# A change to a kernel

A Trainium2 kernel in Tile. Each change is traced through the code before it is run; then its result is given, and at the end why.

## The inputs

From the reference program:

~~~python
kernel_name = 'mk_conv_seq_d2_conv_nhwc96_6575f0'
~~~

The reference program's inputs, by name, type and shape:

~~~text
x: float32 [4, 128, 96, 96]
L0_conv_g_w: float32 [64, 128]
L0_conv_g_b: float32 [64]
L0_conv_theta_w: float32 [64, 128]
L0_conv_theta_b: float32 [64]
L0_conv_phi_w: float32 [64, 128]
L0_conv_phi_b: float32 [64]
L0_conv_W_w: float32 [128, 64]
L0_conv_W_b: float32 [128]
L0_conv_bn_gamma: float32 [128]
L0_conv_bn_beta: float32 [128]
L0_conv_bn_mean: float32 [128]
L0_conv_bn_var: float32 [128]
L1_conv_g_w: float32 [64, 128]
L1_conv_g_b: float32 [64]
L1_conv_theta_w: float32 [64, 128]
L1_conv_theta_b: float32 [64]
L1_conv_phi_w: float32 [64, 128]
L1_conv_phi_b: float32 [64]
L1_conv_W_w: float32 [128, 64]
L1_conv_W_b: float32 [128]
L1_conv_bn_gamma: float32 [128]
L1_conv_bn_beta: float32 [128]
L1_conv_bn_mean: float32 [128]
L1_conv_bn_var: float32 [128]
~~~

## The kernel

This version passes the check below. Parts that the changes do not touch are left out, as marked.

~~~python
from contextlib import ExitStack
import concourse.bass as bass
import concourse.tile as tile
from concourse import mybir
from concourse.bass import ts
from concourse.masks import make_identity
from concourse._compat import with_exitstack
F32 = mybir.dt.float32
I32 = mybir.dt.int32
AF = mybir.ActivationFunctionType
ALU = mybir.AluOpType
AX = mybir.AxisListType
PSUM = bass.MemoryType.PSUM
P = 128
B, C, CI, H, W = 4, 128, 64, 96, 96
HW = H * W
NK = (H // 2) * (W // 2)
QT = 512
NQ = HW // QT
KT = 128
NKT = NK // KT
GT = 6
CC = 4 * W
MC = 384
NMC = NK // MC
BN_EPS = 1e-5
PARAMS = ["g_w", "g_b", "theta_w", "theta_b", "phi_w", "phi_b", "W_w", "W_b",
          "bn_gamma", "bn_beta", "bn_mean", "bn_var"]
PT = 2 * QT
NP = HW // PT
KB = 2
NB = NKT // KB
FIRST = 6
KEYS = (15, 17, 31)
THETAS = 5
TURNS, HALVES, INVERT = (8, 4), (12, 2), (13, 6)
NORM, PROJECT = (1, 10), (3, 12)
SQ = 32
EXPS = 7
WARM = (5, 3)
CYCLE = 2 * NB
ORDER = ((0, 0), (1, 0), (0, 1), (2, 0), (1, 1), (3, 0), (2, 1), (3, 1))
SHIFT = 35.0
SUM_MIN, SUM_MAX = 1e-20, 1e30
@with_exitstack
def shifted_blocks(ctx: ExitStack, tc: tile.TileContext, x: bass.AP, layers, out: bass.AP, flag):
    nc = tc.nc
    const = ctx.enter_context(tc.tile_pool(name="const", bufs=1))
    prep = ctx.enter_context(tc.tile_pool(name="prep", bufs=1))
    xp = ctx.enter_context(tc.tile_pool(name="xp", bufs=3))
    kvp = ctx.enter_context(tc.tile_pool(name="kvp", bufs=2))
    work = ctx.enter_context(tc.tile_pool(name="work", bufs=2))
    ps_sc = ctx.enter_context(tc.tile_pool(name="ps_sc", bufs=2, space=PSUM))
    ps_av = ctx.enter_context(tc.tile_pool(name="ps_av", bufs=1, space=PSUM))
    ps_misc = ctx.enter_context(tc.tile_pool(name="ps_misc", bufs=2, space=PSUM))
# ... lines 56 to 58 left out
    ident = const.tile([P, P], F32, name="ident")
    make_identity(nc, ident)
    eps = const.tile([P, 1], F32, name="eps")
    nc.vector.memset(eps, BN_EPS)
    nshift = const.tile([P, 1], F32, name="nshift")
    nc.vector.memset(nshift, -SHIFT)
    ones = const.tile([P, CI], F32, name="ones")
    nc.vector.memset(ones, 1.0)
    notes = const.tile([P, len(ORDER) * NP + 1, 2], F32, name="notes")
    nc.vector.memset(notes, 0.0)
    limits = const.tile([P, 2], F32, name="limits")
    for i, limit in enumerate((SUM_MAX, 1.0 / SUM_MIN)):
        nc.vector.memset(limits[:, i : i + 1], limit)
    def load_x(b, n=6):
        xt = xp.tile([C, HW], F32, tag="x", name=f"x_{b}")
        src = x[b].rearrange("c h w -> c (h w)")
        for i in range(n):
            nc.sync.dma_start(out=xt[:, ts(i, HW // n)], in_=src[:, ts(i, HW // n)])
        return xt
    def as_row(src):
        return src.rearrange("(o c) -> o c", o=1)
    def transposed(src, rows, cols, name, ps=None):
        if ps is None:
            ps = ps_misc.tile([P, QT], F32, tag="misc", name=f"{name}_ps")
        nc.tensor.transpose(ps[:cols, :rows], src, ident[:rows, :rows])
        t = const.tile([cols, rows], F32, name=name)
        nc.vector.tensor_copy(t, ps[:cols, :rows])
        return t
    def turned(dst, src):
        squares = [(i, j) for i in range(src.shape[0] // SQ) for j in range(src.shape[1] // SQ)]
        def step(some):
            for i, j in some:
                nc.vector.transpose(dst[ts(j, SQ), ts(i, SQ)], src[ts(i, SQ), ts(j, SQ)])
        return [lambda n=n: step(squares[n : n + 4]) for n in range(0, len(squares), 4)]
    class Layer:
        def __init__(self, l, p):
            self.l, self.p, self.col = l, p, {}
        def load_gphi(self, engines):
            self.gphi_nat = prep.tile([2 * CI, C], F32, name=f"gphi_nat_{self.l}")
            for i, key in enumerate(("g", "phi")):
                engines[i].dma_start(out=self.gphi_nat[ts(i, CI), :], in_=self.p[f"{key}_w"])
        def load_theta(self, engine):
            self.theta_nat = prep.tile([CI, C], F32, name=f"theta_nat_{self.l}")
            engine.dma_start(out=self.theta_nat, in_=self.p["theta_w"])
        def load_W(self, engine):
            self.W_nat = prep.tile([C, CI], F32, name=f"W_nat_{self.l}")
            engine.dma_start(out=self.W_nat, in_=self.p["W_w"])
            self.g_b = prep.tile([C, CI], F32, name=f"g_b_{self.l}")
            engine.dma_start(out=self.g_b, in_=self.p["g_b"].partition_broadcast(C))
        def make_std(self):
            self.std = prep.tile([C, 1], F32, name=f"std_{self.l}")
            nc.scalar.activation(self.std, self.col["bn_var"], AF.Sqrt, bias=eps)
        def make_gphi(self):
            self.gphi = transposed(self.gphi_nat, 2 * CI, C, f"gphiT_{self.l}")
        def make_theta(self, ps=None):
            self.theta = transposed(self.theta_nat, CI, C, f"thetaT_{self.l}", ps=ps)
        def make_scale(self):
            nc.vector.reciprocal(self.inv, self.std)
            nc.vector.tensor_mul(self.inv, self.inv, self.col["bn_gamma"])
            nc.vector.tensor_scalar(self.W_bn, self.W_nat, self.inv, None, ALU.mult)
        def steps_gphi(self):
            self.gphi = const.tile([C, 2 * CI], F32, name=f"gphiT_{self.l}")
            return turned(self.gphi, self.gphi_nat)
        def steps_theta(self):
            self.theta = const.tile([C, CI], F32, name=f"thetaT_{self.l}")
            return turned(self.theta, self.theta_nat)
        def steps_W(self):
            self.W = const.tile([2 * CI, C], F32, name=f"WT_{self.l}")
            self.W_bn = prep.tile([C, CI], F32, name=f"W_bn_{self.l}")
            self.inv = prep.tile([C, 1], F32, name=f"inv_{self.l}")
            twice = lambda: nc.scalar.copy(self.W[CI:, :], self.W[:CI, :])
            return [self.make_scale] + turned(self.W[:CI, :], self.W_bn) + [twice, self.make_shift]
        def make_shift(self):
            nc.vector.tensor_mul(self.g_b, self.g_b, self.W_bn)
            through = prep.tile([C, 1], F32, name=f"through_{self.l}")
            nc.vector.tensor_reduce(through, self.g_b, AX.X, ALU.add)
            shift = const.tile([C, 1], F32, name=f"shift_{self.l}")
            nc.vector.tensor_sub(shift, self.col["W_b"], self.col["bn_mean"])
            nc.vector.scalar_tensor_tensor(
                shift, shift, self.inv, self.col["bn_beta"], op0=ALU.mult, op1=ALU.add
            )
            nc.vector.tensor_add(shift, shift, through)
            self.shift = shift
    def columns(wanted, name, engine):
        rows = prep.tile([SQ, C], F32, name=f"rows_{name}")
# ... lines 144 to 148 left out
        def make(ps=None):
            if ps is None:
                cols = const.tile([C, SQ], F32, name=f"cols_{name}")
                for step in turned(cols, rows):
                    step()
            else:
                cols = transposed(rows[: len(wanted), :], len(wanted), C, f"cols_{name}", ps=ps)
            for i, (w, key) in enumerate(wanted):
                w.col[key] = cols[:, i : i + 1]
        return make
    def two_banks(name):
        return [ps_misc.tile([P, QT], F32, tag="misc", name=f"{name}_{i}") for i in range(2)]
    def crosswise(part, take):
        def half(step):
            for c in range(2):
                for i in range(2):
                    out, lhsT, rhs = part(i, ts(i ^ step, CI), c)
                    nc.tensor.matmul(out, lhsT=lhsT, rhs=rhs, start=step == 0, stop=step == 1)
        return (lambda: half(0)), (lambda: half(1)), take
    class Block:
        def __init__(self, xt, w, store, name):
            self.xt, self.w, self.store, self.name = xt, w, store, name
        def begin_keys(self):
            name = self.name
            self.gphi = kvp.tile([P, NK], F32, tag="gphi", name=f"gphi_{name}", bufs=1)
            self.phi = kvp.tile([P, NK], F32, tag="phi", name=f"phi_{name}")
            self.gT = kvp.tile([P, NKT, CI], F32, tag="gT", name=f"gT_{name}")
            self.centre = kvp.tile([P, 1], F32, tag="centre", name=f"centre_{name}")
        def chunk(self, k, rows):
            first, height, left, width = ((0, 8, 0, 64), (8, 8, 0, 64), (0, 16, 64, 32))[k % 3]
            first += k // 3 * 16
            pixels = self.xt[rows, :].rearrange("p (h w) -> p h w", w=W)
            return pixels[:, first : first + height, left : left + width]
        def pool(self, k, ps):
            w = self.chunk(k, slice(0, CI)).shape[2] // 2
            nc.vector.tensor_reduce(
                self.gphi[:, ts(k, KT)].rearrange("p (h w) -> p h w", w=w),
                ps.rearrange("p (h a w b) -> p h w a b", a=2, b=2, w=w),
                AX.XY,
                ALU.max,
            )
        def products(self, k, ps, upper=True, lower=True):
            pixels = self.chunk(k, slice(0, P))
            n = pixels.shape[1] // 2
            some = slice(0 if upper else n, 2 * n if lower else n)
            cols = slice(0 if upper else QT // 2, QT if lower else QT // 2)
            for c in range(2):
                nc.tensor.matmul(
                    ps[ts(c, CI), cols], lhsT=self.w.gphi[:, ts(c, CI)],
                    rhs=pixels[:, some, :], start=True, stop=True,
                )
        def banks(self, j):
            if j % 2 == 0:
                return two_banks(f"gphi_ps_{self.name}_{j}")
            ps = ps_sc.tile([P, PT], F32, tag="sc", name=f"gphi_ps_{self.name}_{j}")
            return [ps[:, ts(i, QT)] for i in range(2)]
        def pooled(self, j):
            pss = self.banks(j)
            for step in (self.products, self.pool):
                for i in range(2):
                    step(j * KB + i, pss[i])
        def pooled_first(self, between):
            pss = self.banks(0) + self.banks(1)
            self.products(0, pss[0])
            self.products(2, pss[2], lower=False)
            between()
            self.pool(0, pss[0])
            self.products(1, pss[1])
            self.pool(1, pss[1])
            self.products(2, pss[2], upper=False)
            self.products(3, pss[3])
            return pss[2:]
        def chunks(self, j):
            pss = two_banks(f"gphi_ps_{self.name}_{j}")
            def part(i, rows, c):
                return (
                    pss[i][ts(c, CI), :], self.w.gphi[rows, ts(c, CI)],
                    self.chunk(j * KB + i, rows),
                )
            def take():
                for i in range(2):
                    self.pool(j * KB + i, pss[i])
            return crosswise(part, take)
        def centring(self, n):
            centre, gphi = self.centre, self.gphi
            nc.vector.tensor_reduce(centre[CI:, :], gphi[CI:, : n * KT], AX.X, ALU.add)
            nc.vector.tensor_scalar(
                centre[CI:, :], centre[CI:, :], -1.0 / (n * KT), None, ALU.mult
            )
        def centred(self, keys):
            nc.scalar.activation(
                self.phi[CI:, keys], self.gphi[CI:, keys], AF.Identity, bias=self.centre[CI:, :]
            )
        def copied(self, keys):
            nc.scalar.copy(self.phi[:CI, keys], self.phi[CI:, keys])
        def batch(self, j):
            self.centred(ts(j, KB * KT))
            self.copied(ts(j, KB * KT))
        def square(self, i, k):
            tiles = ts(i, GT)
            g = self.gphi[:CI, :].rearrange("p (t k) -> p t k", k=KT)
            for c in range(CI // 32):
                nc.vector.transpose(
                    self.gT[ts(k, 32), tiles, ts(c, 32)], g[ts(c, 32), tiles, ts(k, 32)]
                )
    class Pair:
        def __init__(self, blk, p, number):
            self.blk, self.p, self.number = blk, p, number
            self.name = f"{blk.name}_{p}"
            self.es = {}
            self.last = number == len(ORDER) * NP - 1
        def theta(self, ps):
            for h in range(2):
                nc.tensor.matmul(
                    ps[ts(h, CI), :], lhsT=self.blk.w.theta,
                    rhs=self.blk.xt[:, ts(2 * self.p + h, QT)], start=True, stop=True,
                )
        def theta_alone(self):
            pss = two_banks(f"theta_ps_{self.name}")
            def make():
                for c in range(2):
                    for r in range(2):
                        nc.tensor.matmul(
                            pss[r][ts(c, CI), :], lhsT=self.blk.w.theta[ts(r, CI), :],
                            rhs=self.blk.xt[ts(r, CI), ts(2 * self.p + c, QT)],
                            start=True, stop=True,
                        )
            def take():
                self.take_theta(pss[0])
                nc.vector.tensor_add(self.th, self.th, pss[1])
            return make, take
        def take_theta(self, ps):
            self.th = work.tile([P, QT], F32, tag="theta", name=f"theta_{self.name}", bufs=3)
            nc.scalar.activation(self.th, ps, AF.Identity, bias=self.blk.w.col["theta_b"])
        def scores(self, k):
            ps = ps_sc.tile([P, PT], F32, tag="sc", name=f"sc_{self.name}_{k}")
            for c in range(2):
                for h in range(2):
                    nc.tensor.matmul(
                        ps[ts(c, CI), ts(h, QT)],
                        lhsT=self.blk.phi[ts(h, CI), ts(2 * k + c, CI)],
                        rhs=self.th[ts(h, CI), :], start=True, stop=True,
                    )
            e = work.tile([P, PT], F32, tag="exp", name=f"exp_{self.name}_{k}", bufs=EXPS)
            nc.scalar.activation(e, ps, AF.Exp, bias=nshift)
            self.es[k] = e
        def add_up(self, k):
            e = self.es[k]
            if k == 1:
                self.sum = work.tile([P, PT], F32, tag="sum", name=f"sum_{self.name}")
                nc.vector.tensor_add(self.sum, self.es[0], e)
            elif k > 1 and not (self.last and k == NKT - 1):
                nc.vector.tensor_add(self.sum, self.sum, e)
        def values(self, k):
            if k == 0:
                self.av = ps_av.tile([P, PT], F32, tag="av", name=f"av_{self.name}")
# ... lines 305 to 312 left out
            if k == NKT - 1 and not self.last:
                self.halves = work.tile([P, PT], F32, tag="halves", name=f"halves_{self.name}")
                nc.scalar.copy(self.halves, self.av)
        def last_denominators(self):
            n = QT // 2
            self.rc, dens = self.sum[:, :QT], []
            for i in range(2):
                den = ps_sc.tile([P, PT], F32, tag="sc", name=f"den_last_ps_{i}")[:, :n]
                for part in (self.sum, self.es[NKT - 1]):
                    for h in range(2):
                        nc.tensor.matmul(
                            den[ts(h, CI), :], lhsT=ones,
                            rhs=part[:, h * QT + i * n : h * QT + (i + 1) * n],
                            start=part is self.sum, stop=part is not self.sum,
                        )
                dens.append(den)
            for i in (0, 1):
                for k in range(n // P):
                    nc.vector.reciprocal(
                        self.rc[:, ts(i * n // P + k, P)], dens[i][:, ts(k, P)]
                    )
                if i == 0:
                    self.sum_up(dens[1], 0, 1)
            self.sum_up(dens[0], 0, 0)
            for i in range(2):
                self.sum_up(self.rc[:, ts(i, n)], 1, i)
        def sum_up(self, src, what, i):
            n = self.number + i
            nc.scalar.activation(
                self.th[:, : src.shape[1]], src, AF.Identity, accum_out=notes[:, n, what : what + 1]
            )
        def turn(self, h):
            if h == 0:
                self.turned = work.tile(
                    [P, QT], F32, tag="turned", name=f"turned_{self.name}"
                )
                self.parts = work.tile(
                    [P, SQ], F32, tag="parts", name=f"parts_{self.name}", bufs=1
                )
            nc.vector.transpose(self.turned, self.sum[:, ts(h, QT)])
            nc.vector.tensor_reduce(
                self.parts[:, ts(h, QT // SQ)],
                self.turned.rearrange("p (b k) -> p b k", k=SQ), AX.X, ALU.add,
            )
        def invert(self):
            four = work.tile(
                [SQ, P // SQ, SQ], F32, tag="four", name=f"four_{self.name}", bufs=1
            )
            both = work.tile([SQ, 2, SQ], F32, tag="both", name=f"both_{self.name}", bufs=1)
# ... lines 362 to 369 left out
            n = QT // SQ
            for h in range(2):
                row = self.turned[h * CI : h * CI + 1, :]
                nc.sync.dma_start(
                    out=row.rearrange("o (b k) -> o b k", k=SQ), in_=both[ts(h, n), 1, :]
                )
            for h in range(2):
                row = self.turned[h * CI : h * CI + 1, :]
                nc.sync.dma_start(
                    out=self.rc[ts(h, CI), :],
                    in_=row.unsqueeze(1).to_broadcast([1, CI, QT]),
                )
        def add_halves(self):
            self.y = self.halves[:, :QT]
            nc.vector.tensor_add(self.y, self.y, self.halves[:, QT:])
        def normalise(self):
            nc.vector.tensor_mul(self.y, self.y, self.rc)
        def multiply(self):
            self.pss = two_banks(f"W_ps_{self.name}")
            for c in range(2):
                for h in range(2):
                    nc.tensor.matmul(
                        self.pss[h][ts(c, CI), :], lhsT=self.blk.w.W[ts(h, CI), ts(c, CI)],
                        rhs=self.y[ts(h, CI), :], start=True, stop=True,
                    )
        def add(self):
            cols = ts(self.p, PT)
            here = self.blk.xt[:, cols]
# ... lines 398 to 414 left out
        def finish(self, check, result):
            n = QT // 2
            good = check()
            y = work.tile([P, PT], F32, tag="halves", name=f"halves_{self.name}")
# ... lines 419 to 422 left out
            last = ps_sc.tile([P, PT], F32, tag="sc", name=f"W_ps_{self.name}")
# ... lines 424 to 435 left out
            both = slice(2 * self.p * QT, 2 * (self.p + 1) * QT)
            def part(full, i):
                return full.rearrange("p (h i n) -> p h i n", h=2, i=2)[:, :, i, :]
            for i in range(2):
# ... lines 440 to 445 left out
                nc.sync.dma_start(out=part(self.blk.store[:, both], i), in_=here)
    def thetas(both):
        pss = two_banks(f"theta_ps_{both[0].name}")
        def part(i, rows, c):
            pair = both[i]
            return (
                pss[i][ts(c, CI), :], pair.blk.w.theta[rows, :],
                pair.blk.xt[rows, ts(2 * pair.p + c, QT)],
            )
        def take():
            for i in range(2):
                both[i].take_theta(pss[i])
        return crosswise(part, take)
    ws = [Layer(l, p) for l, p in enumerate(layers)]
# ... lines 460 to 467 left out
    other_cols = columns(
        [(w, key) for w in ws for key in rest] + [(ws[1], "theta_b")], "other", nc.sync
    )
    ws[0].load_W(nc.sync)
    ws[1].load_gphi((nc.sync, nc.sync))
    ws[1].load_theta(nc.sync)
    ws[1].load_W(nc.sync)
    blocks = []
    for b, l in ORDER:
        store = out[b].rearrange("c h w -> c (h w)") if l else None
        blocks.append(Block(None, ws[l], store, f"{b}_{l}"))
    def begin(n):
        blocks[n].xt = xs[ORDER[n][0]]
        blocks[n].begin_keys()
    pairs = [Pair(blk, p, n * NP + p) for n, blk in enumerate(blocks) for p in range(NP)]
    total = len(pairs) * NB
    warm = ps_av.tile([P, PT], F32, tag="av", name="warm_ps")
    def busy(n):
        for i in range(n):
            nc.tensor.matmul(warm[:, :P], lhsT=ident, rhs=ident, start=True, stop=True)
    begin(0)
    b0 = blocks[0]
    busy(WARM[0])
# ... lines 491 to 495 left out
    for j in range(1, FIRST):
# ... lines 497 to 502 left out
        if j == 3:
            th = ps_sc.tile([P, PT], F32, tag="sc", name="theta_ps_0")[:, :QT]
# ... lines 505 to 515 left out
    after = {8: [other_cols]}
    for i, step in enumerate(ws[0].steps_W()):
        after[10 + i] = [step]
    steps = ws[1].steps_gphi() + ws[1].steps_theta() + ws[1].steps_W()
    for i, step in enumerate(steps):
        after[CYCLE + i // 3 * CYCLE + (2, 7, 11)[i % 3]] = [step]
    keys = {2 * j: (0, FIRST + j) for j in range(NB - FIRST)}
    squares = {k: [(1, k)] for k in range(4)} | {5: [(2, k) for k in range(4)]}
    spreads, centres = {}, {}
    for n in range(1, len(blocks)):
        cycle = (n - 1) * NP * NB // CYCLE * CYCLE
        for j in range(NB):
            t = cycle + KEYS[j % len(KEYS)] + j // len(KEYS) * CYCLE
            keys[t] = (n, j)
            if j == 0:
                centres[t + 2] = blocks[n]
            if j % len(KEYS) == len(KEYS) - 1:
                spreads[t + 2] = (blocks[n], j // len(KEYS))
# ... lines 534 to 540 left out
    for t in range(total + 1):
        q, s = 2 * (t // CYCLE), t % CYCLE
        even, odd = pairs[q : q + 2] if t < total else (None, None)
        first, second, take = None, *pending
        pending = (None, None)
        if t in keys:
            n, i = keys[t]
            if n and i == 0:
                begin(n)
            first, *pending = blocks[n].chunks(i)
        elif t < total and s == (THETAS if q else THETAS + 1):
# ... lines 552 to 557 left out
        elif gone and s in PROJECT:
# ... lines 559 to 566 left out
        for i in range(KB):
            if t < total:
                pairs[now].scores(j * KB + i)
# ... lines 570 to 573 left out
        for i in range(KB):
            if t < total:
                pairs[now].add_up(j * KB + i)
            if i == 0 and take:
# ... lines 578 to 604 left out
        if t in centres:
            centres[t].centring(KB)
        for i, k in squares.get(t, []):
            b0.square(i, k)
        for k in range(KT // 32):
            if t - k in spreads:
                blk, i = spreads[t - k]
                if k == 0:
                    blk.centred(ts(i, GT * KT))
                if k == 1:
                    blk.copied(ts(i, GT * KT))
                blk.square(i, k)
        for step in after.pop(t, []):
            step()
    assert not after
    good = const.tile([P, 2], F32, name="good")
    def check():
        ps = ps_sc.tile([P, PT], F32, tag="sc", name="good_ps")[:1, :1]
        nc.vector.tensor_reduce(good, notes.rearrange("p n w -> p w n"), AX.X, ALU.add)
        nc.vector.tensor_tensor(good, good, limits, op=ALU.is_le)
        for i in range(2):
            nc.tensor.matmul(
                ps, lhsT=ones[:, :1], rhs=good[:, i : i + 1], start=i == 0, stop=i == 1
            )
        return ps
    def result(ps):
        nc.vector.tensor_scalar(flag, ps, 2 * P - 0.5, None, ALU.is_lt)
    pairs[-1].finish(check, result)
@with_exitstack
def general_blocks(ctx: ExitStack, tc: tile.TileContext, x: bass.AP, layers, out: bass.AP):
    nc = tc.nc
    const = ctx.enter_context(tc.tile_pool(name="const", bufs=1))
    prep = ctx.enter_context(tc.tile_pool(name="prep", bufs=2))
    xp = ctx.enter_context(tc.tile_pool(name="xp", bufs=2))
    yp = ctx.enter_context(tc.tile_pool(name="yp", bufs=1))
    kvp = ctx.enter_context(tc.tile_pool(name="kvp", bufs=2))
    work = ctx.enter_context(tc.tile_pool(name="work", bufs=3))
    ps_max = ctx.enter_context(tc.tile_pool(name="ps_max", bufs=3, space=PSUM))
    ps_sc = ctx.enter_context(tc.tile_pool(name="ps_sc", bufs=2, space=PSUM))
    ps_av = ctx.enter_context(tc.tile_pool(name="ps_av", bufs=2, space=PSUM))
    ps_misc = ctx.enter_context(tc.tile_pool(name="ps_misc", bufs=1, space=PSUM))
    ident = const.tile([P, P], F32, name="ident")
    make_identity(nc, ident)
    eps = const.tile([P, 1], F32, name="eps")
    nc.vector.memset(eps, BN_EPS)
    def load_x(b):
        xt = xp.tile([C, HW], F32, tag="x", name=f"x_{b}")
        src = x[b].rearrange("c h w -> c (h w)")
        n = 6
        for i in range(n):
            nc.sync.dma_start(out=xt[:, ts(i, HW // n)], in_=src[:, ts(i, HW // n)])
        return xt
    def as_column(src):
        return src.rearrange("(c o) -> c o", o=1)
    def column(src, name):
        t = const.tile([src.shape[0], 1], F32, name=name)
        nc.scalar.dma_start(out=t, in_=as_column(src))
        return t
    def transposed(src, rows, cols, name):
        ps = ps_misc.tile([P, QT], F32, tag="misc", name=f"{name}_ps")
        nc.tensor.transpose(ps[:cols, :rows], src, ident[:rows, :rows])
        t = const.tile([cols, rows], F32, name=name)
        nc.vector.tensor_copy(t, ps[:cols, :rows])
        return t
    def load_layer(l, p):
        w = {}
        for name, pair in (("theta", ("theta", "theta")), ("gphi", ("g", "phi"))):
            nat = prep.tile([2 * CI, C], F32, tag="wnat", name=f"{name}_nat_{l}")
            bias = const.tile([2 * CI, 1], F32, name=f"{name}_b_{l}")
# ... lines 674 to 683 left out
        std = const.tile([C, 1], F32, name=f"std_{l}")
        nc.scalar.activation(std, var, AF.Sqrt, bias=eps)
        inv = const.tile([C, 1], F32, name=f"inv_{l}")
        nc.vector.reciprocal(inv, std)
        nc.vector.tensor_mul(inv, inv, gamma)
        shift = const.tile([C, 1], F32, name=f"shift_{l}")
# ... lines 690 to 692 left out
        W_nat = prep.tile([C, CI], F32, tag="Wnat", name=f"W_nat_{l}")
        nc.scalar.dma_start(out=W_nat, in_=p["W_w"])
        W_bn = prep.tile([C, CI], F32, tag="Wbn", name=f"W_bn_{l}")
# ... lines 696 to 698 left out
    def keys_and_values(xt, w, name):
        gphi = kvp.tile([P, NK], F32, tag="gphi", name=f"gphi_{name}")
        phi1 = kvp.tile([CI + 1, NK], F32, tag="phi1", name=f"phi1_{name}")
        gT = kvp.tile([P, NKT, 2 * CI], F32, tag="gT", name=f"gT_{name}")
        nc.gpsimd.memset(phi1[CI:, :], 1.0)
        nc.gpsimd.memset(gT[:, :, CI:], 1.0)
        def pooled(r):
            ps = ps_sc.tile([P, QT], F32, tag="sc", name=f"gphi_ps_{name}_{r}")
# ... lines 707 to 709 left out
            full = work.tile([P, CC], F32, tag="full", name=f"full_{name}_{r}")
            nc.scalar.activation(full, ps[:, :CC], AF.Identity, bias=w["gphi_b"])
            half = work.tile([P, CC // 2], F32, tag="half", name=f"half_{name}_{r}")
# ... lines 713 to 720 left out
        def spread(i):
            keys = ts(i, GT * KT)
            nc.scalar.copy(phi1[:CI, keys], gphi[CI:, keys])
            ps = ps_max.tile([P, QT], F32, tag="mx", name=f"gT_ps_{name}_{i}")
            for j in range(GT):
                nc.tensor.transpose(
                    ps[:, ts(j, CI)], gphi[:CI, ts(i * GT + j, KT)], ident[:CI, :CI]
                )
            nc.vector.tensor_copy(
                gT[:, ts(i, GT), :CI],
                ps[:, : GT * CI].rearrange("p (t c) -> p t c", c=CI),
            )
        per = GT * KT * 4 // CC
# ... lines 734 to 739 left out
    def stage1(xt, w, phis, name):
        th = work.tile([P, QT], F32, tag="theta", name=f"theta_{name}")
        mx = work.tile([P, QT // P, NMC], F32, tag="mxs", name=f"mx_{name}")
        nm = work.tile([P, QT // P], F32, tag="nm", name=f"nm_{name}")
        def theta():
            ps = ps_misc.tile([P, QT], F32, tag="misc", name=f"theta_ps_{name}")
            nc.tensor.matmul(ps, lhsT=w["theta"], rhs=xt, start=True, stop=True)
            nc.scalar.activation(th, ps, AF.Identity, bias=w["theta_b"])
        def pair(a, c):
            pss = []
            for h in range(2):
                ps = ps_max.tile([P, QT], F32, tag="mx", name=f"max_ps_{name}_{a}_{c + h}")
# ... lines 752 to 763 left out
        def negmax():
            nc.vector.tensor_reduce(nm, mx, AX.X, ALU.max, negate=True)
        def row():
            ps = ps_misc.tile([P, QT], F32, tag="misc", name=f"m_ps_{name}")
            for a in range(QT // P):
                nc.tensor.transpose(ps[:1, ts(a, P)], nm[:, a : a + 1], ident)
            nc.scalar.copy(th[CI : CI + 1, :], ps[:1, :])
        steps = {0: theta}
# ... lines 772 to 776 left out
        steps[n] = negmax
        steps[n + 2] = row
        return th, steps
    def finish(av, xt, w, dst, store, name):
        rc = work.tile([CI, QT], F32, tag="rc", name=f"rc_{name}")
        y = work.tile([CI, QT], F32, tag="y", name=f"y_{name}")
        def recip(i):
            nc.vector.reciprocal(rc[:, ts(i, P)], av[CI:, ts(i, P)])
        def norm():
            nc.vector.tensor_mul(y, av[:CI, :], rc)
        def project():
            ps = ps_misc.tile([P, QT], F32, tag="misc", name=f"W_ps_{name}")
            nc.tensor.matmul(ps, lhsT=w["W"], rhs=y, start=True, stop=True)
            nc.vector.scalar_tensor_tensor(
                dst, ps, w["shift"], xt, op0=ALU.add, op1=ALU.add
            )
            if store is not None:
                nc.sync.dma_start(out=store, in_=dst)
        steps = {i: (lambda i=i: recip(i)) for i in range(QT // P)}
        steps[QT // P] = norm
        steps[QT // P + 2] = project
        return steps
    def run(steps):
        for s in sorted(steps):
            steps[s]()
    def stage2(th, phi1, gT, hooks, name):
        av = ps_av.tile([P, QT], F32, tag="av", name=f"av_{name}")
        es = {}
        def scores(k):
            ps = ps_sc.tile([P, QT], F32, tag="sc", name=f"sc_{name}_{k}")
            nc.tensor.matmul(
                ps, lhsT=phi1[:, ts(k, KT)], rhs=th[: CI + 1, :], start=True, stop=True
            )
            e = work.tile([P, QT], F32, tag="exp", name=f"exp_{name}_{k}", bufs=4)
            nc.scalar.activation(e, ps, AF.Exp)
            es[k] = e
# ... lines 813 to 823 left out
    def block(xt, w, yt, store, name):
        gphi, phi1, gT = keys_and_values(xt, w, name)
        phis = (phi1, gphi)
        th, first = stage1(xt[:, ts(0, QT)], w, phis, f"{name}_0")
        run(first)
        ending = {}
        for i in range(NQ):
# ... lines 831 to 839 left out
            else:
                dst = work.tile([C, QT], F32, tag="out", name=f"out_{tag}")
# ... lines 842 to 845 left out
    xt = load_x(0)
    ws = [load_layer(l, p) for l, p in enumerate(layers)]
    for b in range(B):
        nxt = load_x(b + 1) if b + 1 < B else None
        yt = yp.tile([C, HW], F32, tag="y1", name=f"y1_{b}")
        block(xt, ws[0], yt, None, f"{b}_0")
        block(yt, ws[1], None, out[b].rearrange("c h w -> c (h w)"), f"{b}_1")
        xt = nxt
def nonlocal_blocks(tc: tile.TileContext, x: bass.AP, layers, out: bass.AP):
    with tc.tile_pool(name="flag", bufs=1) as pool:
        flag = pool.tile([1, 1], I32, name="flag")
        shifted_blocks(tc, x, layers, out, flag)
        bad = tc.nc.values_load(flag[0:1, 0:1])
        with tc.If(bad > 0):
            general_blocks(tc, x, layers, out)
_INS = ["x"] + [f"L{l}_conv_{p}" for l in range(2) for p in PARAMS]
_OUTS = [((B, C, H, W), "float32")]
def kernel(**inputs):
# ... lines 864 to 870 left out
    for name in _INS:
        a = _np.ascontiguousarray(inputs[name])
        arrays[f"in_{name}_dram"] = a
        args[name] = nc.dram_tensor(f"in_{name}_dram", a.shape, _mybir.dt.from_np(a.dtype), kind="ExternalInput").ap()
    outs = []
    for i, (shape, dtype) in enumerate(_OUTS):
        dt = _mybir.dt.from_np(_np.dtype(dtype))
        outs.append(nc.dram_tensor(f"out_{i}_dram", shape, dt, kind="ExternalOutput").ap())
# ... lines 879 to 885 left out
~~~

## The check

Each version is built for the chip and then run in the instruction-level simulator with its race detector on. The run must end, and the outputs must be finite and agree with the reference within bounds. A version can fail by a data race, a semaphore race, a deadlock, NaN or inf, wrong values, a read of memory that it has not written, or a refusal by the build. The simulator fills memory that was never written with NaN and refuses most reads of bytes that still belong to an earlier tile. Tile gives a tile its slot at its first write; tiles of one tag take their slots in the order in which the code first writes them, while other ready work may be reordered; a deadlock over slots is found when the kernel is built.

## Change 1, to the kernel above

~~~diff
--- before.py
+++ after.py
@@ -31,12 +31,20 @@
 KB = 2
 NB = NKT // KB
 FIRST = 6
-KEYS = (15, 17, 31)
-THETAS = 5
+UR = 16
+NU = H // UR
+UN = 4 * W
+UK = UN // 4
+UB = 2 * UK // 32
+TB = NKT // 2
+UNITS = ((15, 16, 18, 20), (25, 26, 28, 30))
+BUILD = 9
+AFTER = ((1, 1, 2, 4, 5), (1, 2, 2, 3, 4))
+THETAS = (6, 5)
 TURNS, HALVES, INVERT = (8, 4), (12, 2), (13, 6)
-NORM, PROJECT = (1, 10), (3, 12)
+NORM, PROJECT = (1, 10), (3, 13)
 SQ = 32
-EXPS = 7
+EXPS = 6
 WARM = (5, 3)
 CYCLE = 2 * NB
 ORDER = ((0, 0), (1, 0), (0, 1), (2, 0), (1, 1), (3, 0), (2, 1), (3, 1))
@@ -66,6 +74,8 @@
     nc.vector.memset(ones, 1.0)
     notes = const.tile([P, len(ORDER) * NP + 1, 2], F32, name="notes")
     nc.vector.memset(notes, 0.0)
+    stage = const.tile([P, NK], F32, name="stage")
+    sums = [const.tile([P, 2, UN], F32, name=f"sums_{i}") for i in range(2)]
     limits = const.tile([P, 2], F32, name="limits")
     for i, limit in enumerate((SUM_MAX, 1.0 / SUM_MIN)):
         nc.vector.memset(limits[:, i : i + 1], limit)
@@ -94,16 +104,16 @@
         def __init__(self, l, p):
             self.l, self.p, self.col = l, p, {}
         def load_gphi(self, engines):
-            self.gphi_nat = prep.tile([2 * CI, C], F32, name=f"gphi_nat_{self.l}")
+            self.gphi_nat = prep.tile([2 * CI, C], F32, tag="gphi_nat", name=f"gphi_nat_{self.l}")
             for i, key in enumerate(("g", "phi")):
                 engines[i].dma_start(out=self.gphi_nat[ts(i, CI), :], in_=self.p[f"{key}_w"])
         def load_theta(self, engine):
-            self.theta_nat = prep.tile([CI, C], F32, name=f"theta_nat_{self.l}")
+            self.theta_nat = prep.tile([CI, C], F32, tag="theta_nat", name=f"theta_nat_{self.l}")
             engine.dma_start(out=self.theta_nat, in_=self.p["theta_w"])
         def load_W(self, engine):
-            self.W_nat = prep.tile([C, CI], F32, name=f"W_nat_{self.l}")
+            self.W_nat = prep.tile([C, CI], F32, tag="W_nat", name=f"W_nat_{self.l}")
             engine.dma_start(out=self.W_nat, in_=self.p["W_w"])
-            self.g_b = prep.tile([C, CI], F32, name=f"g_b_{self.l}")
+            self.g_b = prep.tile([C, CI], F32, tag="g_b", name=f"g_b_{self.l}")
             engine.dma_start(out=self.g_b, in_=self.p["g_b"].partition_broadcast(C))
         def make_std(self):
             self.std = prep.tile([C, 1], F32, name=f"std_{self.l}")
@@ -119,12 +129,29 @@
         def steps_gphi(self):
             self.gphi = const.tile([C, 2 * CI], F32, name=f"gphiT_{self.l}")
             return turned(self.gphi, self.gphi_nat)
+        def steps_mixed(self):
+            low, high = slice(0, CI), slice(CI, P)
+            g, phi = slice(0, CI), slice(CI, 2 * CI)
+            m = self.mixed = const.tile([P, 3, CI], F32, name=f"mixed_{self.l}")
+            w = self.gphi
+            def crossed():
+                nc.scalar.copy(m[low, 1, :], w[high, phi])
+                nc.scalar.copy(m[high, 2, :], w[low, g])
+                nc.scalar.copy(m[high, 1, :], w[low, phi])
+            def combined():
+                nc.vector.tensor_sub(m[low, 0, :], w[low, phi], m[low, 1, :])
+                nc.vector.tensor_sub(m[high, 0, :], m[high, 1, :], w[high, phi])
+                nc.vector.tensor_sub(m[high, 0, :], m[high, 0, :], m[high, 2, :])
+                nc.vector.tensor_sub(m[high, 1, :], m[high, 2, :], m[high, 1, :])
+                nc.vector.tensor_add(m[high, 2, :], w[high, g], m[high, 0, :])
+                nc.scalar.copy(m[low, 2, :], m[high, 0, :])
+            return [crossed, combined]
         def steps_theta(self):
             self.theta = const.tile([C, CI], F32, name=f"thetaT_{self.l}")
             return turned(self.theta, self.theta_nat)
         def steps_W(self):
             self.W = const.tile([2 * CI, C], F32, name=f"WT_{self.l}")
-            self.W_bn = prep.tile([C, CI], F32, name=f"W_bn_{self.l}")
+            self.W_bn = prep.tile([C, CI], F32, tag="W_bn", name=f"W_bn_{self.l}")
             self.inv = prep.tile([C, 1], F32, name=f"inv_{self.l}")
             twice = lambda: nc.scalar.copy(self.W[CI:, :], self.W[:CI, :])
             return [self.make_scale] + turned(self.W[:CI, :], self.W_bn) + [twice, self.make_shift]
@@ -168,12 +195,19 @@
     class Block:
         def __init__(self, xt, w, store, name):
             self.xt, self.w, self.store, self.name = xt, w, store, name
+            self.whole, self.gphi = False, stage
         def begin_keys(self):
             name = self.name
-            self.gphi = kvp.tile([P, NK], F32, tag="gphi", name=f"gphi_{name}", bufs=1)
             self.phi = kvp.tile([P, NK], F32, tag="phi", name=f"phi_{name}")
             self.gT = kvp.tile([P, NKT, CI], F32, tag="gT", name=f"gT_{name}")
             self.centre = kvp.tile([P, 1], F32, tag="centre", name=f"centre_{name}")
+        def keys_of(self, k, c, h):
+            if self.whole:
+                return self.phi[ts(h, CI), ts(2 * k + c, CI)]
+            plane = h if k < TB else 1 - h
+            return self.planes()[ts(h, CI), plane, ts(2 * (k % TB) + c, CI)]
+        def planes(self):
+            return self.phi.rearrange("p (i n) -> p i n", i=2)
         def chunk(self, k, rows):
             first, height, left, width = ((0, 8, 0, 64), (8, 8, 0, 64), (0, 16, 64, 32))[k % 3]
             first += k // 3 * 16
@@ -251,6 +285,120 @@
                 nc.vector.transpose(
                     self.gT[ts(k, 32), tiles, ts(c, 32)], g[ts(c, 32), tiles, ts(k, 32)]
                 )
+    class Unit:
+        def __init__(self, blk, u):
+            self.blk, self.u, self.name = blk, u, f"{blk.name}_{u}"
+            self.s = stage[:, : 4 * UN].rearrange("p (i n) -> p i n", i=4)
+            self.keys = stage[:, 4 * UN : 4 * UN + 4 * UK]
+            self.half = stage[:CI, 4 * UN + 4 * UK :].rearrange("p (c n) -> p c n", c=2)
+        def pixels(self, i, rows):
+            some = self.blk.xt[rows, ts(self.u, UR * W)]
+            return some.rearrange("p (c i n) -> p c i n", c=2, i=2)[:, :, i, :]
+        def build(self):
+            low, high = slice(0, CI), slice(CI, P)
+            one, two = sums
+            nc.sync.dma_start(out=one, in_=self.pixels(0, slice(0, P)))
+            nc.sync.dma_start(out=two[high], in_=self.pixels(1, low))
+            for dst, src in (
+                (one[high], self.pixels(0, low)), (two[high], one[high]),
+                (one[low], self.pixels(1, low)),
+            ):
+                nc.gpsimd.dma_start(out=dst, in_=src, accum_op=ALU.add)
+            nc.sync.dma_start(out=self.half, in_=two[high, :, UN // 2 :])
+        def build_rest(self):
+            low, high = slice(0, CI), slice(CI, P)
+            two = sums[1]
+            nc.sync.dma_start(out=two[low], in_=self.pixels(1, high))
+            nc.gpsimd.dma_start(out=two[low], in_=two[high], accum_op=ALU.add)
+        def both(self, *some):
+            for c in range(2):
+                for bank, lhsT, rhs in some:
+                    nc.tensor.matmul(
+                        bank[ts(c, CI), :UN], lhsT=lhsT, rhs=rhs[:, c, :], start=True, stop=True
+                    )
+        def part(self, lhsT, rhs, i):
+            for c in range(2):
+                nc.tensor.matmul(
+                    self.pss[0][ts(c, CI), ts(i, UN // 2)], lhsT=lhsT, rhs=rhs[:, c, :],
+                    start=True, stop=True,
+                )
+        def first(self):
+            self.pss = two_banks(f"unit_ps_{self.name}")
+            self.A, self.B = (ps[:, :UN] for ps in self.pss)
+            low, high, w = slice(0, CI), slice(CI, P), self.blk.w.gphi
+            self.both(
+                (self.pss[0], w[low, :CI], self.pixels(1, low)),
+                (self.pss[1], w[high, :CI], self.pixels(1, high)),
+            )
+            nc.scalar.copy(self.s[:, 0, :], self.A)
+        def first_sum(self):
+            nc.vector.tensor_add(self.s[:, 1, :], self.s[:, 0, :], self.B)
+        def second(self):
+            self.part(self.blk.w.mixed[CI:, 0, :], sums[1][CI:, :, : UN // 2], 0)
+        def second_rest(self):
+            self.part(self.blk.w.mixed[:CI, 2, :], self.half, 1)
+        def second_sum(self):
+            nc.vector.tensor_add(self.s[:, 0, :], self.s[:, 0, :], self.A)
+        def third(self):
+            m = self.blk.w.mixed
+            self.both(
+                (self.pss[0], m[CI:, 1, :], sums[0][CI:]),
+                (self.pss[1], m[:CI, 0, :], sums[0][:CI]),
+            )
+        def third_sum(self):
+            nc.vector.tensor_add(self.s[:, 3, :], self.s[:, 0, :], self.A)
+            nc.vector.tensor_sub(self.s[:, 2, :], self.B, self.s[:, 3, :])
+            nc.vector.tensor_sub(self.s[:, 0, :], self.B, self.s[:, 0, :])
+        def fourth(self):
+            m = self.blk.w.mixed
+            self.both(
+                (self.pss[0], m[:CI, 1, :], sums[1][:CI]),
+                (self.pss[1], m[CI:, 2, :], self.pixels(0, slice(CI, P))),
+            )
+        def fourth_sum(self):
+            nc.vector.tensor_add(self.s[:, 3, :], self.s[:, 3, :], self.A)
+            nc.vector.tensor_add(self.s[:, 0, :], self.s[:, 0, :], self.B)
+        def pool(self, i):
+            nc.vector.tensor_reduce(
+                self.keys[:, ts(i, 2 * UK)].rearrange("p (h w) -> p h w", w=W // 2),
+                self.s[:, ts(i, 2), :].rearrange(
+                    "p i (h a w b) -> p (i h) w a b", a=2, b=2, w=W // 2
+                ),
+                AX.XY,
+                ALU.max,
+            )
+        def centring(self):
+            centre = self.blk.centre
+            nc.vector.tensor_reduce(centre[:CI, :], self.keys[:CI, 2 * UK :], AX.X, ALU.add)
+            nc.vector.tensor_scalar(
+                centre[:CI, :], centre[:CI, :], -1.0 / (2 * UK), None, ALU.mult
+            )
+            nc.scalar.copy(centre[CI:, :], centre[:CI, :])
+        def parts(self):
+            b = self.u * UB
+            while b < (self.u + 1) * UB:
+                n = min((self.u + 1) * UB, (b // TB + 1) * TB) - b
+                yield b - self.u * UB, n, b // TB, b % TB
+                b += n
+        def spread(self):
+            src = self.keys[:, 2 * UK :].rearrange("p (b k) -> p b k", k=32)
+            planes = self.blk.planes().rearrange("p i (t k) -> p i t k", k=KT)
+            for m, n, k, t in self.parts():
+                dst = planes[:, :, t : t + n, ts(k, 32)]
+                nc.scalar.activation(
+                    dst[:, 0], src[:, m : m + n, :], AF.Identity, bias=self.blk.centre
+                )
+                for h in range(2):
+                    nc.scalar.copy(dst[ts(1 - h, CI), 1], dst[ts(h, CI), 0])
+        def square(self, side):
+            src = self.keys[ts(side, CI), : 2 * UK].rearrange("p (b k) -> p b k", k=32)
+            for m, n, k, t in self.parts():
+                t += side * TB
+                for c in range(CI // 32):
+                    nc.vector.transpose(
+                        self.blk.gT[ts(k, 32), t : t + n, ts(c, 32)],
+                        src[ts(c, 32), m : m + n, :],
+                    )
     class Pair:
         def __init__(self, blk, p, number):
             self.blk, self.p, self.number = blk, p, number
@@ -280,15 +428,14 @@
         def take_theta(self, ps):
             self.th = work.tile([P, QT], F32, tag="theta", name=f"theta_{self.name}", bufs=3)
             nc.scalar.activation(self.th, ps, AF.Identity, bias=self.blk.w.col["theta_b"])
-        def scores(self, k):
+        def scores(self, k, rowwise=False):
             ps = ps_sc.tile([P, PT], F32, tag="sc", name=f"sc_{self.name}_{k}")
-            for c in range(2):
-                for h in range(2):
-                    nc.tensor.matmul(
-                        ps[ts(c, CI), ts(h, QT)],
-                        lhsT=self.blk.phi[ts(h, CI), ts(2 * k + c, CI)],
-                        rhs=self.th[ts(h, CI), :], start=True, stop=True,
-                    )
+            for i in range(4):
+                h, c = divmod(i, 2) if rowwise else (i % 2, i // 2)
+                nc.tensor.matmul(
+                    ps[ts(c, CI), ts(h, QT)], lhsT=self.blk.keys_of(k, c, h),
+                    rhs=self.th[ts(h, CI), :], start=True, stop=True,
+                )
             e = work.tile([P, PT], F32, tag="exp", name=f"exp_{self.name}_{k}", bufs=EXPS)
             nc.scalar.activation(e, ps, AF.Exp, bias=nshift)
             self.es[k] = e
@@ -344,7 +491,7 @@
         def turn(self, h):
             if h == 0:
                 self.turned = work.tile(
-                    [P, QT], F32, tag="turned", name=f"turned_{self.name}"
+                    [P, QT], F32, tag="turned", name=f"turned_{self.name}", bufs=1
                 )
                 self.parts = work.tile(
                     [P, SQ], F32, tag="parts", name=f"parts_{self.name}", bufs=1
@@ -367,17 +514,18 @@
             nc.vector.reciprocal(both[:, 1, :], both[:, 0, :])
             nc.vector.tensor_reduce(notes[:SQ, self.number, :], both, AX.X, ALU.add)
             self.rc = self.halves[:, QT:]
-            n = QT // SQ
-            for h in range(2):
-                row = self.turned[h * CI : h * CI + 1, :]
+            n = QT // SQ // 2
+            first = CI + self.number % 2 * SQ
+            for i in range(4):
+                row = stage[first + i : first + i + 1, NK - UN :][:, : QT // 2]
                 nc.sync.dma_start(
-                    out=row.rearrange("o (b k) -> o b k", k=SQ), in_=both[ts(h, n), 1, :]
-                )
-            for h in range(2):
-                row = self.turned[h * CI : h * CI + 1, :]
+                    out=row.rearrange("o (b k) -> o b k", k=SQ), in_=both[ts(i, n), 1, :]
+                )
+            for i in range(4):
+                row = stage[first + i : first + i + 1, NK - UN :][:, : QT // 2]
                 nc.sync.dma_start(
-                    out=self.rc[ts(h, CI), :],
-                    in_=row.unsqueeze(1).to_broadcast([1, CI, QT]),
+                    out=self.rc[ts(i // 2, CI), ts(i % 2, QT // 2)],
+                    in_=row.unsqueeze(1).to_broadcast([1, CI, QT // 2]),
                 )
         def add_halves(self):
             self.y = self.halves[:, :QT]
@@ -469,9 +617,6 @@
         [(w, key) for w in ws for key in rest] + [(ws[1], "theta_b")], "other", nc.sync
     )
     ws[0].load_W(nc.sync)
-    ws[1].load_gphi((nc.sync, nc.sync))
-    ws[1].load_theta(nc.sync)
-    ws[1].load_W(nc.sync)
     blocks = []
     for b, l in ORDER:
         store = out[b].rearrange("c h w -> c (h w)") if l else None
@@ -487,6 +632,7 @@
             nc.tensor.matmul(warm[:, :P], lhsT=ident, rhs=ident, start=True, stop=True)
     begin(0)
     b0 = blocks[0]
+    b0.whole = True
     busy(WARM[0])
     ws[0].make_gphi()
     busy(WARM[1])
@@ -513,24 +659,51 @@
     for k in range(KT // 32):
         b0.square(0, k)
     xs[1] = load_x(1)
-    after = {8: [other_cols]}
+    after = {8: [other_cols], 9: ws[0].steps_mixed()}
     for i, step in enumerate(ws[0].steps_W()):
         after[10 + i] = [step]
-    steps = ws[1].steps_gphi() + ws[1].steps_theta() + ws[1].steps_W()
+    after[9] += [lambda: ws[1].load_gphi((nc.sync, nc.sync)), lambda: ws[1].load_theta(nc.sync)]
+    after[16] = [lambda: ws[1].load_W(nc.sync)]
+    steps = [lambda i=i: late_steps("gphi", i) for i in range(4)]
+    steps += [lambda i=i: late_steps("mixed", i) for i in range(2)]
+    steps += [lambda i=i: late_steps("theta", i) for i in range(2)]
+    steps += [lambda i=i: late_steps("W", i) for i in range(5)]
+    made = {}
+    def late_steps(what, i):
+        if i == 0:
+            made[what] = getattr(ws[1], f"steps_{what}")()
+        made[what][i]()
     for i, step in enumerate(steps):
         after[CYCLE + i // 3 * CYCLE + (2, 7, 11)[i % 3]] = [step]
     keys = {2 * j: (0, FIRST + j) for j in range(NB - FIRST)}
     squares = {k: [(1, k)] for k in range(4)} | {5: [(2, k) for k in range(4)]}
-    spreads, centres = {}, {}
+    stages, tails = {}, {}
+    def later(t, step):
+        tails.setdefault(t, []).append(step)
     for n in range(1, len(blocks)):
         cycle = (n - 1) * NP * NB // CYCLE * CYCLE
-        for j in range(NB):
-            t = cycle + KEYS[j % len(KEYS)] + j // len(KEYS) * CYCLE
-            keys[t] = (n, j)
-            if j == 0:
-                centres[t + 2] = blocks[n]
-            if j % len(KEYS) == len(KEYS) - 1:
-                spreads[t + 2] = (blocks[n], j // len(KEYS))
+        for u in range(NU):
+            unit = Unit(blocks[n], u)
+            at = [cycle + u // 2 * 2 * CYCLE // 2 + i for i in UNITS[u % 2]]
+            for i, t in enumerate(at):
+                assert t not in stages
+                stages[t] = (unit, i)
+            if u == 0:
+                later(cycle + BUILD, lambda n=n: begin(n))
+                later(cycle + BUILD, unit.build)
+                later(cycle + BUILD, unit.build_rest)
+            else:
+                later(free[0], unit.build)
+                later(free[1], unit.build_rest)
+            free = at[2:]
+            when = [at[3] + i for i in AFTER[u % 2]]
+            later(when[0], lambda unit=unit: unit.pool(1))
+            if u == 0:
+                later(when[0], unit.centring)
+            later(when[1], lambda unit=unit: unit.pool(0))
+            later(when[2], unit.spread)
+            for i in range(2):
+                later(when[3 + i], lambda unit=unit, i=i: unit.square(i))
     loads = {4 * NB + 7: 2, 31 * NB + 6: 3}
     late = len(pairs) - 2
     ends = {
@@ -543,12 +716,16 @@
         even, odd = pairs[q : q + 2] if t < total else (None, None)
         first, second, take = None, *pending
         pending = (None, None)
+        unit, stage_of = stages.get(t, (None, None))
+        assert unit is None or (t not in keys and second is None)
         if t in keys:
             n, i = keys[t]
-            if n and i == 0:
-                begin(n)
             first, *pending = blocks[n].chunks(i)
-        elif t < total and s == (THETAS if q else THETAS + 1):
+        elif unit:
+            first = (unit.first, unit.second, unit.third, unit.fourth)[stage_of]
+            second = unit.second_rest if stage_of == 1 else None
+            take = (unit.first_sum, unit.second_sum, unit.third_sum, unit.fourth_sum)[stage_of]
+        elif t < total and s == THETAS[q > 0]:
             if q < late:
                 first, *pending = thetas(pairs[q + 1 : q + 3])
             else:
@@ -566,7 +743,7 @@
                 xs[loads[t]] = load_x(loads[t])
         for i in range(KB):
             if t < total:
-                pairs[now].scores(j * KB + i)
+                pairs[now].scores(j * KB + i, rowwise=stage_of == 1 and i == 1)
             if i == 0 and first:
                 first()
         if second:
@@ -574,7 +751,7 @@
         for i in range(KB):
             if t < total:
                 pairs[now].add_up(j * KB + i)
-            if i == 0 and take:
+            if i == (stage_of == 1) and take:
                 take()
         if t == 0:
             b0.batch(FIRST - 1)
@@ -602,21 +779,13 @@
                 even.normalise()
         if t == total - 1:
             odd.last_denominators()
-        if t in centres:
-            centres[t].centring(KB)
         for i, k in squares.get(t, []):
             b0.square(i, k)
-        for k in range(KT // 32):
-            if t - k in spreads:
-                blk, i = spreads[t - k]
-                if k == 0:
-                    blk.centred(ts(i, GT * KT))
-                if k == 1:
-                    blk.copied(ts(i, GT * KT))
-                blk.square(i, k)
+        for step in tails.pop(t, []):
+            step()
         for step in after.pop(t, []):
             step()
-    assert not after
+    assert not after and not tails
     good = const.tile([P, 2], F32, name="good")
     def check():
         ps = ps_sc.tile([P, PT], F32, tag="sc", name="good_ps")[:1, :1]
~~~

### Trace

1. The hunks, in order.
- Constants: `UN` = 384, `UK` = 96, `UB` = 6, `TB` = 9, `NU` = 6; `UNITS`, `BUILD`, `AFTER`; `THETAS` (6, 5), `PROJECT` (3, 13), `EXPS` 6.
- `const` gains `stage` [128, 2304] and two `sums` [128, 2, 384].
- `prep` tiles of both layers share tags, one slot each.
- `steps_mixed`: tile `mixed` [128, 3, 64], scalar copies, vector sums.
- `Block`: `gphi` becomes `stage`; `keys_of`, `planes`.
- `Unit`: DMAs into `sums` and `half`, matmuls into two `misc` banks, sums, pooling, `spread`, `square`.
- `scores`: order and `keys_of`.
- `turned` gets `bufs=1`; `invert` bounces through `stage` rows 64..67 or 96..99, columns 1920..2175.
- Layer 1 loads and steps are deferred; `stages`/`tails` replace `keys`/`spreads`/`centres`.

2. SBUF per partition, in bytes. `xp` 110592. `kvp`: `phi` 18432, `gT` 9216, `centre` 64. `work`: theta 6144, exp 24576, sum 8192, halves 8192, turned 2048, parts 128, four 512, both 256. New and grown `const`: `stage` 9216, `sums` 6144, `mixed` 1536. Other `const`: ident 512, ones 256, notes 608, gphiT 1024, thetaT 512, WT 1024, columns and scalars about 500. `prep`: 1792 plus about 1300 for rows and scalars. The total is near 212800, against about 212992 usable.
The estimate is too coarse, so the difference decides. Added: 9216 + 6144 + 1536 = 16896. Removed: `gphi` 9216, one exp slot 4096, one turned slot 2048, second `prep` copies 512 + 512 + 256 + 256 + 256 = 1792; total 17152. That assumes the layers held separate slots before. The net is −256.

3. Operand legality in `combined`. Each two-input vector op pairs `low` with `low` or `high` with `high`; partition moves are `nc.scalar.copy`. In `Unit` every two-input op has one input in PSUM at most. Accumulating DMAs are on `nc.gpsimd`, the engine that the Trainium skill's "DMA: Bandwidth & Descriptors" requires for them. Concurrent row tiles in `both` write `pss[0]` and `pss[1]`, different banks.

4. Row tiles in one bank. `second` reads partitions 64..127 and `second_rest` reads 0..63, both writing `pss[0]` partitions 0..127. The Trainium skill's "PSUM — Partial Sum Buffer" says different row tiles may not access one bank at once. At t = 16 the order is `scores(0)`, `second`, `scores(1, rowwise=True)`, `second_rest`. With `rowwise` the four matmuls between them run h = 0, 0, 1, 1. Does that separate the two? Matmuls complete in program order, but the two h = 0 matmuls can overlap `second`. The two h = 1 matmuls use the same rows and columns as `second`, so they follow it, and `second_rest` starts after them. `third` writes bank A from high rows only after `second_sum` has read A. Whether the race detector accepts array occupancy as an order, the Trainium skill does not say; this stays open.

5. Algebra. Let Xl, Xh be channel halves, 0 and 1 the pixel groups i, and G, F the halves of the g and phi weights.
`one` = [Xl0+Xl1 ; Xh0+Xl0]; `two` high = Xl1+Xh0+Xl0 = T; `two` low = Xh1+T.
m low: 0 = Fl−Fh, 1 = Fh. m high: 0 = M = Fl−Fh−Gl, 1 = Gl−Fl, 2 = Gh+M. m low 2 = M.
s0 = Gl·Xl1; s1 = Gl·Xl1+Gh·Xh1 = g1. Then s0 += M·T.
`third`: A = (Gl−Fl)(Xh0+Xl0), B = (Fl−Fh)(Xl0+Xl1). s3 = Gl·Xl1+M·Xl1−Fh(Xh0+Xl0) = (Fl−Fh)Xl1−Fh(Xh0+Xl0).
s2 = B−s3 = Fl·Xl0+Fh·Xh0 = phi0.
s0 = B−s0 = Gl·Xl0−M·Xh0.
`fourth`: s3 += Fh(Xh1+T) gives Fl·Xl1+Fh·Xh1 = phi1; s0 += (Gh+M)Xh0 gives g0. All four products come out right.

6. Pooling and key layout. Each group is 384 pixels, 4 image rows, 96 keys; `pool(0)` fills g in `keys[:, :192]`, `pool(1)` phi in `[192:384]`. Partition half c holds set c. Global block b = 6u+m runs 0..35, with k = b // 9 and t = b % 9; u = 1 splits into (m 0, n 3, k 0, t 6) and (m 3, n 3, k 1, t 0). `square(side)` places set `side` in tile t + 9·side, rows 32k. `keys_of`: tile k < 9, h = 0 reads low plane 0 (set 0), h = 1 reads high plane 1 (copy of set 0); k ≥ 9 reads low plane 1 and high plane 0, both set 1. Keys and values agree. `centre` is copied to both halves, so one shift applies to all keys.

7. Timing. CYCLE = 18, a block lasts 81 steps. Block 1: units at 15..20, 25..30, 33..38, ..., u = 5 at 61..66, last tail 70, before 81. Block 2: cycle 72, build at 81, last tail 142, before 162. Block 2's x is block 0's output: u = 0 needs pixels 0..1535 at 81, and u = 5 builds at 72+54 = 126, after block 0's pairs end. Block 7 (cycle 486, 486 = 6·81) reads block 5's output, whose last pair ends at 486 and is projected at s = 3 or 13 of that cycle; its last pixels are wanted at 540.
Stage values of s are 15, 16, 0, 2, 7, 8, 10, 12, missing `THETAS` 5, 6 and `PROJECT` 3, 13; step 6 after s = 5 and steps 4, 14 hold no unit. `misc` banks of a unit are held over 15..20 and 25..30; `thetas` takes at 24 (7 for q = 0), and no other `two_banks` falls inside.

8. Reuse of `sums` and `stage`. `build` of unit u+1 is traced at the tail of unit u's third stage and overwrites `one`, `two[high]`, `half`; `fourth` reads only `sums[1][:CI]`, rewritten by `build_rest` after it. `s` columns 0..767: `pool(0)` at 21 and 32, next `first` at 25 and 33. `keys`: squares end 25 and 34, next pools at 31 and 39. Block 0's use of `stage`: last chunk take at t = 5, squares at 5; `build` writes `half` at 9. The placement of block 0's `batch` calls and the `INVERT` call is left out. `invert` uses partitions 64 and up, `half` those below 64, disjoint.

9. Deferred weights. `ws[0].mixed` is traced at 9, used at 16. Layer 1 steps: i = 0..12 at 20, 25, 29, 38, 43, 47, ..., i = 7 at 61, i = 12 at 92; `mixed` done at 47, first use 87; W first used after 162. Single slots: `W_nat` and `g_b` reload at 16, after `make_shift` at 15 (`after[10..15]`: scale, two turns, `twice`, `make_shift` is five steps, 10..14). `W_bn` is rewritten at 65. `gphi_nat` is released after `make_gphi`. Exp with 6 slots: `values` timing is left out.

10. Weighing. No certain fault shows in the printed lines; values, layout, space and order close. The riskiest access is `second_rest` into the bank of `second`, closed only by `rowwise=stage_of == 1 and i == 1`. After it rank a slot deadlock from `EXPS = 6` and the thin space margin. The forecast is a pass.

Verdict before the run: it passes the check (chance of passing: 66 in 100).

### Result

The version failed with a data race.

~~~text
PsumBankConflict: PSUM bank conflict (core 0): PE WRITE(unit_ps_1_0_0_0_765) and the earlier PE WRITE(unit_ps_1_0_0_0_765) both use PSUM bank 7, partitions 0-31, and nothing orders them: the earlier instruction is PE instruction #328 and engine PE is only synchronized with PE instructions through #315. PSUM collision: two Tensor Engine matmuls from different row tiles (stationary operands at SBUF partitions 64 and 0, tiling mode 64x64) write the same PSUM bank quadrant (partitions 0-63 and 0-63) without ordering. The PE array runs different row tiles of one tiling mode concurrently; on trn2 this is NRT error 1004 (PSUM_COLLISION) at 4 or more fp32 columns per matmul and silently wrong sums at 1-2 columns.
Prior Instruction I-797 :  PE Matmult wait:S[Activation_49]>=61 out=[dt.float32@unit_ps_1_0_0_0_765_set:[[512, 64], [1, 192]]] in=[dt.float32@sums_1_100_set+49152:[[768, 64], [1, 192]], dt.float32@mixed_0_251_set+12288:[[192, 64], [1, 64]]] start_tensor_calc=True stop_tensor_calc=True tile_size=(64, 64) tile_position=(64, 0) 
Current Instruction I-806 :  PE Matmult wait:S[DMAHW7_49]>=80 out=[dt.float32@unit_ps_1_0_0_0_765_set+192:[[512, 64], [1, 192]]] in=[dt.float32@stage_98_set+1920:[[2304, 64], [1, 192]], dt.float32@mixed_0_251_set+128:[[192, 64], [1, 64]]] start_tensor_calc=True stop_tensor_calc=True tile_size=(64, 64) tile_position=(0, 0) 
~~~

## Trying a fix

Step 4 named this pair and left it open: I-797 is a matmul of `second` (stationary at partition 64), I-806 one of `second_rest` (partition 0), both in bank 7. PE is synchronized only through #315, before #328, so `rowwise` is no order. `second_rest` needs the other bank, already free after `first_sum`.

~~~diff
--- before.py
+++ after.py
@@ -320,5 +320,5 @@
             for c in range(2):
                 nc.tensor.matmul(
-                    self.pss[0][ts(c, CI), ts(i, UN // 2)], lhsT=lhsT, rhs=rhs[:, c, :],
+                    self.pss[i][ts(c, CI), ts(i, UN // 2)], lhsT=lhsT, rhs=rhs[:, c, :],
                     start=True, stop=True,
                 )
@@ -339,5 +339,7 @@
             self.part(self.blk.w.mixed[:CI, 2, :], self.half, 1)
         def second_sum(self):
-            nc.vector.tensor_add(self.s[:, 0, :], self.s[:, 0, :], self.A)
+            for i, bank in enumerate((self.A, self.B)):
+                cols = ts(i, UN // 2)
+                nc.vector.tensor_add(self.s[:, 0, cols], self.s[:, 0, cols], bank[:, cols])
         def third(self):
             m = self.blk.w.mixed
~~~

`second` now fills columns 0..191 of `pss[0]` and `second_rest` columns 192..383 of `pss[1]`. The latter waits for `first_sum`, which read all of B. `third` keeps the same row tile per bank, and `fourth` swaps them only after `third_sum` has read both. No tile is added. The risks are a second fault hidden until now in the accumulating DMAs, the left-out `values` lines or the `stage` reuse; the bank fault itself should be gone. Chance of passing: 82 in 100.

The patched version passed the check.

The run confirms that with `self.pss[i]` and the split `second_sum` the check reports no bank conflict and the values agree; the patched version was not run on a chip. The patch cures the fault, since each row tile of this stage has its own bank. It costs one more vector add per unit, and `second_rest` now also waits for `first_sum`. Whether `rowwise` is still needed was not tested.

## Why change 1 failed

The rule is in the Trainium skill's "PSUM — Partial Sum Buffer": different row tiles may not access one PSUM bank at once, and software must synchronize them; disjoint columns do not help.

In the kernel before the change, `crosswise` also writes one bank from both row tiles, but `pending` holds `half(1)` back to the next step. Three `scores` tiles are traced between the halves, and `ps_sc` has two slots, so the third waits for the exp of the first, whose matmuls are queued after `half(0)`. In the change only one `scores` tile lies between, and its slot was freed by an exp of the step before.

The skill records error 1004 for such writes when they overlap on trn2. Whether the four intervening matmuls keep these two apart on a chip was not tested.

The trace in hindsight. Step 4 found the pair and the rule, then left it: "this stays open". Step 10 counted it as "closed only by `rowwise=stage_of == 1 and i == 1`" and forecast a pass on an admitted gap. The assumption was that array occupancy orders the writes: "they follow it, and `second_rest` starts after them." That is queue order. The printed code showed no wait between the two: `second_sum` comes after both. With `pss[1]` idle after `first_sum`, the shared `self.pss[0]` was the plain suspect.

Corrections: step 1 says that `keys` is replaced, but it stays for the chunks of block 0; only its entries for the later blocks go. Step 9's "after `make_shift` at 15" is 14, as its own bracket shows. Layer 1's `mixed` is first used at 88, by `second`; at 87 `first` reads only `gphi`. The margin after 47 holds either way. The lesser risks, `EXPS = 6` and the space margin, remain in the patched version and did no harm there.

To carry over. When a change makes matmuls of one tiling mode with stationary operands on different partition ranges write one PSUM bank and quadrant, even in disjoint columns, look for separate banks, a wait that covers the first matmul's completion, or an explicit drain. Other matmuls queued between them do not count as that wait, unless one of them waits on work that itself had to wait for the first matmul or a later one.
